# A change to a kernel

A Trainium2 kernel in raw Bass. Each change is traced through the code before it is run; then its result is given, and at the end why.

## The inputs

From the reference program:

~~~python
kernel_name = 'mk_metaformer_d1_conv_nchw512_r2_ff7dfa'
~~~

The reference program's inputs, by name, type and shape:

~~~text
x: float32 [4, 256, 32, 32]
L0_conv_gn_gamma: float32 [256]
L0_conv_gn_beta: float32 [256]
L0_conv_qkv_w: float32 [768, 256, 16]
L0_conv_qkv_b: float32 [768]
L0_conv_proj_w: float32 [256, 256, 5]
L0_conv_proj_b: float32 [256]
~~~

## The kernel

This version passes the check below. Parts that the changes do not touch are left out, as marked.

~~~python
from contextlib import ExitStack
import concourse.bass as bass
from concourse import mybir
F32 = mybir.dt.float32
F16 = mybir.dt.float16
I32 = mybir.dt.int32
ALU = mybir.AluOpType
ACT = mybir.ActivationFunctionType
X = mybir.AxisListType.X
ABSMAX = bass.bass_isa.ReduceOp.absmax
P = 128
NB, T, C = 4, 1024, 256
CT = C // P
HALF = T // 2
TAPS, PTAPS = 16, 5
PH_TAPS = TAPS // 2
# ... lines 17 to 19 left out
PAIRS, TILES = 2, 3
STEPS = PAIRS * NB
# ... lines 22 to 24 left out
SEQW = HALF + PH_TAPS
# ... lines 26 to 31 left out
def build(nc, x_tok, w_qkv, b_qkv, gamma, beta, w_proj, b_proj, ident_in, group_in, ramp_in, out_tok):
    with ExitStack() as ctx:
# ... lines 34 to 45 left out
        arena = sb("arena", [P, 5 * T], F32)
        prob = arena[:, 0:T]
        probT = arena[:, T:5 * T].bitcast(F16).rearrange("p (l s t) -> p l s t", l=2, s=8)
        eo = arena[:, 0:CT * 2 * SEQW].rearrange("p (c r w) -> p c r w", c=CT, r=2)
        diff = arena[:, CT * 2 * SEQW:2 * CT * 2 * SEQW].rearrange("p (d c w) -> p d c w", d=2, c=CT)
# ... lines 51 to 60 left out
        ln = sb("ln", [P, NB, 8, 2], F32)
        st = sb("st", [P, 8, 6], F32)
        gs = sb("gs", [P, CT, 4], F32)
        gn = sb("gn", [P, CT, 4], F32)
# ... lines 65 to 68 left out
        am = sb("am", [P, 8], F32)
# ... lines 70 to 81 left out
        PWN = PAIRS * PTAPS * C
        pws = Wf[:, 0:2 * PWN].bitcast(F32)
        pw = Wf[:, 2 * PWN:4 * PWN].rearrange("p (l a k o) -> p l a k o", l=2, a=PAIRS, k=PTAPS)
        WT = 2 * CT * 3 * PH_TAPS * P
        BUF = 2 * 2 * 8 * C
        pbb = Wf[:, 4 * PWN:4 * PWN + 2 * C].bitcast(F32)
        xf = Wf[:, WT:WT + BUF].bitcast(F32).rearrange("p (n i c) -> p n i c", n=2, i=8)
        base = Wf[:, 2 * WT - BUF // 2:2 * WT + BUF // 2].bitcast(F32).rearrange("p (n i c) -> p n i c", n=2, i=8)
        x1, ob = (Uf[:, q * BUF:(q + 1) * BUF].bitcast(F32).rearrange("p (n i c) -> p n i c", n=2, i=8) for q in range(2))
        small = Uf[:, 2 * BUF:2 * BUF + 2240].bitcast(F32)
        zz = small[:, 0:512].rearrange("p (i c) -> p i c", i=8)
# ... lines 93 to 97 left out
        alpha = sb("alpha", [P, STEPS], F32)
        nmr = sb("nmr", [P, NB, 8], F32)
        pwsc = sb("pwsc", [P, 2], F32)
# ... lines 101 to 104 left out
        names = """par_in pads x_in0 x_in1 z_done zv_done zT_done gstat_done gmm_done ab_done eo_done diff_done uhi_done
            ulo_done ln_sq ln_var gn_var gn_sq ws_in0 ws_in1 wam_done war_done wsc_done wsum_done whi_done wlo_done
# ... lines 107 to 113 stand in the diff
            def __init__(self, eng, name, run, per_run, start=None):
                self.eng, self.sem, self.per_run, self.n = eng, S[name], per_run, 0
                self.start = run * per_run if start is None else start
            def done(self, ins):
                ins.then_inc(self.sem, 1)
                self.n += 1
            def wait(self):
                self.eng.wait_ge(self.sem, self.start + self.n)
            def step(self, ins):
                self.done(ins)
                self.wait()
# ... lines 125 to 132 left out
        def rstd(ch, eng, var, eps, out, sq_asked, sq_done, runs):
# ... lines 134 to 137 left out
            v.tensor_scalar(n, var, eps, None, ALU.add).then_inc(S[sq_asked], 1)
# ... lines 139 to 142 left out
            ch.step(v.tensor_scalar(s, s, -0.5, 1.5, ALU.mult, ALU.add))
            ch.step(v.tensor_tensor(out, q, s, ALU.mult))
        WSTAGES = ("wmax0", "wmax1", "wscale", "wsum0", "wsum1", "wsum2", "wsum3", "w00", "w01", "w10", "w11")
        def tile_weights(m, slots):
            return [(slot, (kind, m)) for slot, kind in zip(slots, WSTAGES)]
        def table(*lists):
            t = {}
            for slot, entry in sorted(sum(lists, []), key=lambda e: e[0]):
                t.setdefault(slot, []).append(entry)
            return t
# ... lines 153 to 175 stand in the diff
            for i in range(8):
# ... lines 177 to 188 stand in the diff
        def wait(eng, name, value):
            if not (is_int(value) and value <= 0):
                eng.wait_ge(S[name], value)
        def pa(n, p):
            return p - 1 if is_int(n) and n % NB == 0 else p
        def ba(n, b):
            return (n - 1) % NB if is_int(n) else b - 1
        block = ctx.enter_context(nc.Block())
        @block.sync
        def _(sp):
# ... lines 199 to 222 left out
            sp.wait_ge(S["conv_done"], 9 * STEPS - 6)
            sp.dma_start(pws, w_proj).then_inc(S["pws_in"], 16)
            sp.dma_start(pbb, b_proj.to_broadcast([P, C])).then_inc(S["pw_in"], 16)
            sp.wait_ge(S["conv_done"], 9 * STEPS - 3)
            for b in range(NB):
                if b >= 2:
                    sp.wait_ge(S["base_done"], b - 1)
                sp.dma_start(xf[:, b % 2, :, :].rearrange("p (j r) c -> p j (r c)", r=2), xv[b]) \
                    .then_inc(S[f"xf_in{b % 2}"], 16)
            for run, (b, i, n) in enumerate(RUNS):
                sp.wait_ge(S["o_done"], run + 1)
                sp.dma_start(ov[b][:, i // 2:(i + n) // 2], ob[:, b % 2, i:i + n, :].rearrange("p (j r) c -> p j (r c)", r=2)) \
                    .then_inc(S[f"out_sent{b % 2}"], 16)
            sp.wait_ge(S["out_sent0"], 16 * 2)
            sp.wait_ge(S["out_sent1"], 16 * 3)
# ... lines 238 to 245 stand in the diff
                    for h in range(int(kind[4]) * SUMS // 4, (int(kind[4]) + 1) * SUMS // 4):
                        c, t = h // (SUMS // CT), h % (SUMS // CT) * SUM_TAPS
                        wait(pool, "wlo_done", PARTS * k + h - 1 if h >= 2 else PARTS * (k - 1) + SUMS)
                        pool.wait_ge(S[f"ws_in{c}"], 16 * (k + 1))
                        g.tensor_tensor(wsum[:, h % 2], wst[:, c, 0, t:t + SUM_TAPS], wst[:, c, 1, t:t + SUM_TAPS],
                                        ALU.add).then_inc(S["wsum_done"], 1)
# ... lines 252 to 257 stand in the diff
                            .then_inc(S["diff_done"], 1)
                    def low(q):
                        if q:
                            pool.wait_ge(S["diff_done"], 2 * k + q)
                            pool.wait_ge(S["ulo_done"], 3 * k + q)
                        pool.wait_ge(S["eo_done"], 4 * k + 2)
                        pool.wait_ge(S["uhi_done"], 3 * k + q + 1)
                        g.tensor_tensor(U[:, 1, :, k, q, 0:SEQW - 1], seq[q], U[:, 0, :, k, q, 0:SEQW - 1],
                                        ALU.subtract).then_inc(S["ulo_done"], 1)
                    if k:
                        low(0)
                    difference(0)
                    difference(1)
                    low(1)
                    low(2)
                if kind == "pads":
                    pool.wait_ge(S["wlo_done"], 6 * PARTS)
                    for p in range(PAIRS):
# ... lines 276 to 285 stand in the diff
                    pool.wait_ge(S["c_z"], k + 1)
                    g.tensor_tensor(base[:, k % 2], base[:, k % 2], pbb[:, :].rearrange("p (o c) -> p o c", o=1)
                                    .to_broadcast([P, 8, C]), ALU.add).then_inc(S["base_done"], 1)
            def amax(run):
                pool.wait_ge(S["yam_done"], run + 1)
                g.tensor_tensor(am[:, 6:7], am[:, 2:3], ramp[:, 1, 1:2], ALU.mult)
                pool.drain()
                g.partition_all_reduce(amr[:, 2:3], am[:, 6:7], P, ABSMAX).then_inc(S["yar_done"], 1)
            pool.wait_ge(S["bam_done"], 1)
            g.partition_all_reduce(amr[:, 1:2], am[:, 1:2], P, ABSMAX).then_inc(S["bar_done"], 1)
            g.memset(eo[:, :, :, 0:LEFT], 0.0).then_inc(S["pads"], 1)
            g.memset(eo[:, :, :, LEFT + HALF:SEQW], 0.0).then_inc(S["pads"], 1)
            for kind in START["gpsimd"]:
# ... lines 299 to 306 stand in the diff
                        amax(3 * n)
                    if i == 12:
                        amax(3 * n + 1)
            step(0, False, 0)
            with pool.Fori(1, NB - 1) as n:
                step(n, True)
            step(NB - 1, True, NB - 1)
            step(NB, True, NB)
            with pool.Fori(NB + 1, STEPS - 1) as n:
                step(n, True)
# ... lines 317 to 335 stand in the diff
                          bias=ab[:, c, 1:2], scale=ab[:, c, 0:1]).then_inc(S["eo_done"], 1)
                if kind == "ln":
                    sqrt("ln_var", "ln_sq", k + 1, 8)
                    act.wait_ge(S["z_nm"], k + 1)
                    for i in range(ZA if k == 0 else 8):
                        a(xs[:, k % 2, i, :], xs[:, k % 2, i, :], ACT.Identity, bias=nmr[:, k, i:i + 1],
                          scale=ln[:, k, i, 1:2]).then_inc(S["z_done"], 1)
                if kind == "gn":
                    sqrt("gn_var", "gn_sq", k + 1, CT)
                    act.wait_ge(S["ab_done"], k + 1)
                    act.wait_ge(S["pads"], 2)
                    wait(act, "ulo_done", 3 * k)
                    wait(act, "diff_done", 2 * k)
                    phase(0)
                    act.wait_ge(S["eo_done"], 4 * k + 2)
                    a(U[:, 0, :, k, 0, 0:SEQW - 1], eo[:, :, 0, 1:SEQW], ACT.Copy).then_inc(S["uhi_done"], 1)
                if kind == "phase":
                    phase(1)
                if kind == "split":
                    for d in range(2):
# ... lines 356 to 361 stand in the diff
                        act.wait_ge(S["conv_done"], 27 + 3 * j + 1 + ("ws", "w0", "w1").index(kind[:2]))
                scale = wsc[:, 0, k:k + 1]
                if kind.startswith("wsum"):
                    for h in range(int(kind[4]) * SUMS // 4, (int(kind[4]) + 1) * SUMS // 4):
                        act.wait_ge(S["wsum_done"], SUMS * k + h + 1)
                        c, t = h // (SUMS // CT), h % (SUMS // CT) * SUM_TAPS
                        a(W[:, j, 0, c, 0, t:t + SUM_TAPS], wsum[:, h % 2], ACT.Copy, scale=scale) \
                            .then_inc(S["whi_done"], 1)
                if kind in ("w00", "w01", "w10", "w11"):
                    q, c = int(kind[1]), int(kind[2])
                    a(W[:, j, 0, c, 1 + q], wst[:, c, q], ACT.Copy, scale=scale).then_inc(S["whi_done"], 1)
            def qk_hi(run, hd, part):
# ... lines 374 to 408 stand in the diff
                        vt = psT[:, :].rearrange("p (s h c) -> p s h c", s=8, h=2)
                        a(vT[:, :, 0, 0:D], vt[:, :, 0, :], ACT.Copy, scale=vscale[:, 0:1]).then_inc(S["vh_done"], 1)
                        a(vT[:, :, 1, D:P], vt[:, :, 1, :], ACT.Copy, scale=vscale[:, 0:1]).then_inc(S["vh_done"], 1)
                    if attn and 1 <= i <= UNITS:
# ... lines 413 to 416 left out
                        a(probT[:, 0, :, u % 4 * P:(u % 4 + 1) * P], psT[:, :].rearrange("p (s t) -> p s t", s=8),
                          ACT.Copy).then_inc(S["ph_done"], 1)
# ... lines 419 to 425 left out
                    if conv and i in (2, 8, 14):
                        j = i // 6
                        act.wait_ge(S["conv_done"], 9 * n + 3 * j + 1)
                        wait(act, "y1_done", 3 * n + j)
                        a(m_sb[:, :], bank[0][:, :], ACT.Identity, bias=qb[:, 3 * p + j:3 * p + j + 1],
                          scale=isc[:, 3 * p + j:3 * p + j + 1]).then_inc(S["m_done"], 1)
# ... lines 432 to 434 left out
                    if attn and i in (5, 9, 13, 17):
# ... lines 436 to 439 left out
                        a(hbuf[R:R + D, 0, :], psV[O:O + D, :], ACT.Copy, scale=2.0 ** -PROB_BITS) \
                            .then_inc(S["ht_done"], 1)
                        act.wait_ge(S["hs_done"], 4 * k + gi + 1)
                        a(H[pa(n, p)][R:R + D, 0, ba(n, b), r, 1:1 + HALF], hbuf[R:R + D, 1, :], ACT.Copy) \
                            .then_inc(S["hh_done"], 1)
# ... lines 445 to 452 stand in the diff
            with act.Fori(1, NB - 1) as n:
                step(n, 0, n, True, True)
            step(NB - 1, 0, NB - 1, True, True, NB - 1)
            step(NB, 1, 0, True, True, NB)
            with act.Fori(NB + 1, STEPS - 1) as n:
                step(n, 1, n - NB, True, True)
            step(STEPS - 1, 1, NB - 1, True, True, STEPS - 1)
            step(STEPS, 2, 0, True, False)
        @block.tensor
        def _(pe):
# ... lines 463 to 469 left out
            def z_transpose(b):
                wait(pe, "eo_done", 4 * b)
# ... lines 472 to 485 left out
            def project(b, i, p):
                q, (j, r) = 8 * b + i, (i // 2, i % 2)
# ... lines 488 to 494 stand in the diff
                elif q < 3:
                    pe.wait_ge(S[("m_done", "y0_done", "y1_done")[q]], 3 * STEPS)
                else:
                    pe.wait_ge(S["pj_used"], q - 2)
                for t in range(PTAPS):
                    d = r + t - 2
                    col = 1 + d // 2 + j * P
                    for hl, wl in ((0, 0), (0, 1), (1, 0)):
                        last = mm(bank[q % 3][:, p * C:(p + 1) * C], H[p][:, hl, b, d % 2, col:col + P],
                                  pw[:, wl, p, t, :], start=(t == 0 and hl + wl == 0),
                                  stop=(t == PTAPS - 1 and hl == 1), skip_group_check=True)
                if p == PAIRS - 1:
                    last.then_inc(S["pj_done"], 1)
# ... lines 508 to 514 stand in the diff
                            group_mean(e)
                    if attn and i in (5, 9, 13, 17):
                        gi = (i - 5) // 4
# ... lines 518 to 526 left out
                                          stop=(s + l == 8))
                        last.then_inc(S["pv_done"], 1)
                    if attn and 1 <= i <= UNITS:
# ... lines 530 to 535 stand in the diff
                        for s in range(8):
                            last = tr(psT[:, s * P:(s + 1) * P], prob[:, s * P:(s + 1) * P], ident[:, :])
                        last.then_inc(S["t_done"], 1)
# ... lines 539 to 549 left out
                    if conv:
                        q = i // 2
                        j, kind = q // 3, q % 3
# ... lines 553 to 560 stand in the diff
                        bb = fresh(b)
                        for t in range(PH_TAPS):
                            for wl, ul in ((0, 0), (0, 1), (1, 0)):
# ... lines 564 to 568 left out
                    if not conv:
                        for kind, e, *tile in LATE.get(i, []):
                            if kind == "tile":
                                project(e, *tile)
                if conv:
# ... lines 574 to 576 left out
                    else:
                        pe.wait_ge(S["eo_done"], 4 * NB)
# ... lines 579 to 594 left out
        def _(dve):
            v = nc.vector
            def layer_norm_stats(ch, src, dst):
                for i in range(8):
                    ch.done(v.bn_stats(st[:, i, :], src[:, i, :]))
                ch.wait()
                for i in range(8):
                    ch.done(v.bn_aggr(dst[:, i, :], st[:, i, :]))
                ch.wait()
            def layer_norm(b):
# ... lines 605 to 611 left out
                if b == 0:
                    dve.wait_ge(S["z_nm"], 1)
                    for i in range(ZA, 8):
                        v.tensor_scalar(xs[:, 0, i, :], xs[:, 0, i, :], ln[:, 0, i, 1:2], nmr[:, 0, i:i + 1], ALU.mult,
                                        ALU.add).then_inc(S["zv_done"], 1)
            group_chains = [Chain(dve, "c_g", b, 19) for b in range(NB)]
            def group_stats(b):
# ... lines 619 to 623 left out
                ch.wait()
                for c in range(CT):
                    ch.done(v.bn_aggr(gs[:, c, 0:2], st[:, 2 * c:2 * c + 2, :].rearrange("p a b -> p (a b)")))
                ch.wait()
                ch.step(v.tensor_tensor(gs[:, :, 2], gs[:, :, 0], gs[:, :, 0], ALU.mult))
                v.tensor_tensor(gs[:, :, 1], gs[:, :, 1], gs[:, :, 2], ALU.add).then_inc(S["gstat_done"], 1)
            def group_norm(b):
# ... lines 631 to 636 left out
                rstd(ch, dve, gn[:, :, 3], 1e-5, gn[:, :, 1], "gn_var", "gn_sq", b + 1)
                ch.step(v.tensor_tensor(gn[:, :, 1], gn[:, :, 1], par[:, 0, :], ALU.mult))
                ch.step(v.tensor_tensor(gn[:, :, 2], gn[:, :, 0], gn[:, :, 1], ALU.mult))
                ch.step(v.tensor_tensor(gn[:, :, 2], par[:, 1, :], gn[:, :, 2], ALU.subtract))
                wait(dve, "eo_done", 4 * b)
                ch.done(v.tensor_scalar(ab[:, :, 0], gn[:, :, 1], usc[:, 0:1], None, ALU.mult))
                v.tensor_scalar(ab[:, :, 1], gn[:, :, 2], usc[:, 0:1], None, ALU.mult).then_inc(S["ab_done"], 1)
                ch.end()
            def weights(kind, m):
                j = m % 3
                if kind in ("wmax0", "wmax1"):
                    c = int(kind[4])
# ... lines 649 to 658 stand in the diff
                        .then_inc(S["wsc_done"], 1)
                    ch.end()
                if kind.startswith("wsum"):
                    for h in range(int(kind[4]) * SUMS // 4, (int(kind[4]) + 1) * SUMS // 4):
                        c, t = h // (SUMS // CT), h % (SUMS // CT) * SUM_TAPS
                        dve.wait_ge(S["whi_done"], PARTS * m + h + 1)
                        v.scalar_tensor_tensor(W[:, j, 1, c, 0, t:t + SUM_TAPS], wsum[:, h % 2],
                                               wsc[:, 0, m:m + 1], W[:, j, 0, c, 0, t:t + SUM_TAPS],
                                               ALU.mult, ALU.subtract).then_inc(S["wlo_done"], 1)
                if kind in ("w00", "w01", "w10", "w11"):
                    q, c = int(kind[1]), int(kind[2])
# ... lines 670 to 676 stand in the diff
                    group_stats(k)
                if kind == "gn":
                    group_norm(k)
                if kind == "low":
# ... lines 681 to 688 stand in the diff
                dve.wait_ge(S["yar_done"], run + 1)
                if j == 0:
# ... lines 691 to 698 left out
            def finish_y(n, p, j):
# ... lines 700 to 702 left out
                v.scalar_tensor_tensor(y[:, HALF:T], bank[2][:, :], isc[:, 3 * p + j:3 * p + j + 1], m_sb[:, :], ALU.mult,
                                       ALU.add).then_inc(S["y1_done"], 1)
                dve.wait_ge(S["y1_done"], 3 * n + j + 1)
                dve.wait_ge(S["y0_done"], 3 * n + j + 1)
                v.tensor_reduce(am[:, 2:3], y[:, :], X, ALU.max, apply_absolute_value=True).then_inc(S["yam_done"], 1)
            def qk_lo(run, hd, runs):
                ch = Chain(dve, "c_k", runs, 3)
                dve.wait_ge(S["qk_hi"], 2 * runs + 2)
                ch.done(v.scalar_tensor_tensor(stack[D:P, hd, 0, :], yqk[0:D, :], ysc[0:D, 0:1], stack[0:D, hd, 0, :],
                                               ALU.mult, ALU.subtract))
                ch.step(v.scalar_tensor_tensor(stack[D:P, hd, 2, :], yqk[D:P, :], ysc[D:P, 0:1], stack[D:P, hd, 1, :],
                                               ALU.mult, ALU.subtract))
# ... lines 715 to 717 left out
            def tile_stats(b, i):
                dve.wait_ge(S["pj_used"], 8 * b + i + 1)
                v.bn_stats(xst[:, b % 2, i, :], x1[:, b % 2, i, :]).then_inc(S["bn_done"], 1)
            def project(b, i):
                q = 8 * b + i
                ch = Chain(dve, "c_x", q, 1)
# ... lines 724 to 729 stand in the diff
                                               ALU.mult, ALU.add))
                v.scalar_tensor_tensor(x, bank[q % 3][:, C:2 * C], alpha[:, NB + b:NB + b + 1], x, ALU.mult, ALU.add) \
                    .then_inc(S["pj_used"], 1)
                ch.end()
# ... lines 734 to 742 stand in the diff
                score, found = tail[:, 0:3, 0:count], tail[:, 3:6, 0:count]
                mark, shl, shr, a1, a2 = (tail[:, 6 + q, 0:count] for q in range(5))
                whole = [taili[:, q, 0:count] for q in range(7)]
                hots = hot[:, 0:count, :]
# ... lines 747 to 762 stand in the diff
                    dve.wait_ge(S["bn_done"], 8 * b + i0 + count)
                    for i in range(i0, i0 + count):
                        ch.done(v.bn_aggr(ln[:, b, i, :], xst[:, b % 2, i, :]))
                    ch.wait()
                if kind == "norm":
# ... lines 768 to 779 stand in the diff
                        ch.step(v.tensor_reduce(tail[:, w, 0:count], hots, X, ALU.max))
                    ch.step(v.tensor_scalar(found, score, -1.0, 16.0, ALU.mult, ALU.add))
                    ch.step(v.scalar_tensor_tensor(found, score, 0.5, found, ALU.is_gt, ALU.mult))
                if kind == "shift":
                    value, by, left, right, both, low_digit, high_digit = whole
                    for q, c in ((mark, 0), (shl, 39), (shr, 40)):
                        ch.done(v.tensor_scalar(q, zz[:, 0:count, c], 0.5, None, ALU.is_gt))
                    ch.done(v.scalar_tensor_tensor(value, found[:, 1, :], 16.0, found[:, 0, :], ALU.mult, ALU.add))
                    ch.step(v.tensor_copy(by, found[:, 2, :]))
                    ch.done(v.tensor_tensor(a1, mark, shl, ALU.mult))
                    ch.done(v.tensor_tensor(left, value, by, ALU.logical_shift_left))
# ... lines 791 to 800 left out
                if kind == "mark":
# ... lines 802 to 804 left out
                    ch.wait()
                    ch.step(v.tensor_scalar(digit, digit, -1.0, None, ALU.add))
                    dve.wait_ge(S["ob_done"], 8 * b + i0 + count)
                    for q, off in enumerate((64, 72)):
                        ch.step(v.tensor_tensor(hots, ramp[:, 1:2, :].to_broadcast([P, count, 16]),
                                                digit[:, q, :].rearrange("p (i o) -> p i o", o=1)
                                                .to_broadcast([P, count, 16]), ALU.is_equal))
                        w = ob[:, b % 2, tiles, off:off + 16]
                        last = v.scalar_tensor_tensor(w, hots, 2.0, w, ALU.mult, ALU.add)
                        if q == 0:
                            ch.step(last)
                        else:
                            last.then_inc(S["o_done"], 1)
                    ch.end()
# ... lines 819 to 826 stand in the diff
                        dve.wait_ge(S["s_done"], 16 * k + u + 1)
                        ch.step(v.reduce_max(smx[:, 0:1], psS[:, :], X))
                        v.tensor_scalar(smx[:, 1:2], smx[:, 0:1], esc[:, hd, 1:2], None, ALU.mult) \
                            .then_inc(S["nb_done"], 1)
                    if attn and i == 0:
                        vt = psT[:, :].rearrange("p (s h c) -> p s h c", s=8, h=2)
                        dve.wait_ge(S["vh_done"], 2 * k + 2)
                        for hd in range(2):
                            v.scalar_tensor_tensor(vT[:, :, hd, D * (1 - hd):D * (2 - hd)], vt[:, :, hd, :], vscale[:, 0:1],
                                                   vT[:, :, hd, D * hd:D * (hd + 1)], ALU.mult, ALU.subtract) \
# ... lines 837 to 856 left out
                    if conv and i in (4, 10, 16):
# ... lines 858 to 860 left out
                        if j == 0:
                            wait(dve, "vt_done", n)
                        else:
                            wait(dve, "qk_hi", 4 * n + 2 * (j - 1))
                        y = yv if j == 0 else yqk
                        v.scalar_tensor_tensor(y[:, 0:HALF], bank[1][:, :], isc[:, 3 * p + j:3 * p + j + 1], m_sb[:, :],
                                               ALU.mult, ALU.add).then_inc(S["y0_done"], 1)
# ... lines 868 to 873 left out
                    if attn and i in (5, 9, 13, 17):
# ... lines 875 to 879 left out
                        v.scalar_tensor_tensor(hbuf[R:R + D, 1, :], psV[R:R + D, :], 2.0 ** -PROB_BITS,
                                               hbuf[R:R + D, 0, :], ALU.mult, ALU.add).then_inc(S["hs_done"], 1)
                        dve.wait_ge(S["hh_done"], 4 * k + gi + 1)
                        v.tensor_tensor(Hb[R:R + D, 1, ba(n, b), r, 1:1 + HALF], hbuf[R:R + D, 1, :],
# ... lines 884 to 892 stand in the diff
            ch = Chain(dve, "c_b", 0, 6)
            ch.done(v.tensor_reduce(am[:, 4:5], par[:, 0, :], X, ALU.max, apply_absolute_value=True))
            ch.step(v.tensor_reduce(am[:, 5:6], par[:, 1, :], X, ALU.max, apply_absolute_value=True))
            v.tensor_scalar(am[:, 1:2], am[:, 4:5], (8.0 * T) ** 0.5, am[:, 5:6], ALU.mult, ALU.add) \
# ... lines 897 to 900 left out
            for kind in START["vector"][1:]:
                extra(kind, 0)
# ... lines 903 to 940 left out
        args.append(nc.dram_tensor(name, a.shape, mybir.dt.from_np(a.dtype), kind="ExternalInput").ap())
# ... lines 942 to 946 left out
~~~

## The check

Each version is built for the chip and then run in the instruction-level simulator with its race detector on. The run must end, and the outputs must be finite and agree with the reference within bounds. A version can fail by a data race, a semaphore race, a deadlock, NaN or inf, wrong values, a read of memory that it has not written, or a refusal by the build. The simulator fills memory that was never written with NaN and refuses most reads of bytes that still belong to an earlier tile.

## Change 1, to the kernel above

~~~diff
--- before.py
+++ after.py
@@ -107,7 +107,7 @@
             bam_done bar_done conv_done m_done y0_done y1_done yam_done yar_done ysc_done
             s_done nb_done e_done pn_done t_done ph_done pl_done pv_done ht_done hs_done hh_done hl_done z_nm bn_done pws_in
             vt_done vh_done vl_done qk_hi qk_done pw_in pwam_done pwar_done pwsc_done pwhi_done pw_done
-            xf_in0 xf_in1 xf_used zf_done base_done pj_done pj_used f_var f_sq f_nm ob_done o_done out_sent0 out_sent1
+            xf_in0 xf_in1 xf_used zf_done base_done pj_done pj_used f_var f_sq f_nm zz_done ob_done o_done out_sent0 out_sent1
             c_a c_b c_g c_m c_w c_u c_y c_s c_k c_x c_f c_p c_z""".split()
         S = {n: sem(n) for n in names}
         class Chain:
@@ -153,23 +153,26 @@
         def batch_input(b, *slots):
             return [(slot, (kind, b)) for slot, kind in zip(slots, ("ln", "zT", "gstat", "gmm", "gn", "phase", "split"))]
         EXTRA = {
-            0: table(batch_input(1, 0, 4, 4, 7, 7, 7, 7), tile_weights(1, (1, 1, 1, 2, 2, 2, 2, 2, 2, 2, 2)),
-                     batch_input(2, 7, 10, 10, 12, 12, 12, 12), tile_weights(2, (8, 8, 8, 9, 9, 9, 9, 9, 9, 9, 9)),
-                     batch_input(3, 12, 14, 14, 16, 16, 16, 16)),
-            3: table(tile_weights(3, (1, 3, 4, 5, 5, 5, 5, 6, 7, 8, 8)), tile_weights(4, (9, 10, 11, 11, 11, 12, 12, 15, 16, 16, 17))),
-            4: table(tile_weights(5, (2, 3, 4, 4, 4, 5, 5, 6, 7, 8, 9)), [(10, ("pads", 0))]),
-            STEPS - 1: {8: [("pwmax", 0)], 11: [("pw", 0)], 15: [("base", 0)]},
+            0: table(batch_input(1, 0, 4, 4, 7, 7, 7, 10), tile_weights(1, (1, 1, 1, 2, 2, 2, 2, 2, 2, 2, 2)),
+                     batch_input(2, 6, 10, 10, 13, 13, 13, 14), tile_weights(2, (8, 8, 8, 9, 9, 9, 9, 9, 9, 9, 9)),
+                     batch_input(3, 11, 15, 15, 16, 16, 16, 17)),
+            3: table(tile_weights(3, (1, 3, 4, 4, 5, 6, 7, 7, 8, 8, 9)), tile_weights(4, (11, 12, 14, 14, 15, 16, 17))),
+            4: table(list(zip((1, 3, 3, 4), [(kind, 4) for kind in WSTAGES[7:]])),
+                     tile_weights(5, (6, 7, 8, 8, 9, 10, 11, 11, 12, 13, 14)), [(15, ("pads", 0))]),
+            STEPS - 1: {8: [("pwmax", 0)], 10: [("pwscale", 0)], 11: [("pw", 0)], 12: [("pw", 1)],
+                        **{15 + q // 2: [("base", 0, 4 * (q // 2)), ("base", 0, 4 * (q // 2) + 2)] for q in (0, 2)}},
         }
-        START = {"vector": ("ln", "wmax0", "wmax1", "gstat", "wscale", "gn", "wsum0", "low", "wsum1", "wsum2", "wsum3",
-                            "w00", "w01", "w10", "w11"),
+        START = {"vector": ("ln", "wmax0", "wmax1", "gstat", "wscale", "gn", "wsum0", "low", "wsum1", "split", "wsum2",
+                            "wsum3", "w00", "w01", "w10", "w11"),
                  "scalar": ("ln", "wsum0", "gn", "wsum1", "phase", "wsum2", "wsum3", "w00", "w01", "split", "w10", "w11"),
-                 "gpsimd": ("wscale", "wsum0", "wsum1", "wsum2", "wsum3", "split")}
+                 "gpsimd": ("wmax1", "wsum0", "wsum1", "wsum2", "wsum3", "split")}
         RUNS = ((0, 0, 8), (1, 0, 8), (2, 0, 8), (3, 0, 4), (3, 4, 4))
         LATE = {}
         def late(slot, kind, b, *more):
             LATE.setdefault(slot, []).append((kind, b) + more)
-        for b, slot in ((1, 1), (2, 8), (3, 14)):
-            late(slot, "base", b)
+        for b, slots in ((1, (1, 2, 3, 3)), (2, (7, 8, 9, 9)), (3, (13, 13, 14, 15))):
+            for q, slot in enumerate(slots):
+                late(slot, "base", b, 2 * q)
         LEFT_OVER = 3
         BESIDE = 3 * 16 - LEFT_OVER
         for b in range(NB):
@@ -177,12 +180,15 @@
                 for p in range(PAIRS):
                     h = 16 * b + 2 * i + p
                     late(h * (UNITS + 1) // BESIDE if h < BESIDE else SLOTS - 1 if b < 3 else SLOTS + i, "tile", b, i, p)
-        late_slots = {"stats": (7, 13, 19, 22, 25), "norm": (8, 14, 19, 22, 25), "ob": (8, 14, 19, 22, 25),
-                      "zz": (9, 15, 20, 22, 25), "find": (9, 15, 20, 23, 25), "shift": (10, 16, 21, 24, 25),
-                      "mark": (11, 17, 21, 24, 25)}
-        for run in range(len(RUNS)):
-            for kind, slots in late_slots.items():
-                late(slots[run], kind, run)
+        late_slots = {"stats": (6, 14, 19, 22, 25), "norm": (6, 14, 19, 22, 25), "zz": (7, 15, 19, 22, 25),
+                      "find": (8, 17, 20, 23, 25), "shift": (11, 18, 21, 23, 25), "mark": (12, 18, 21, 24, 25)}
+        ob_slots = ((7, 8, 9, 10), (15, 16, 16, 17), (19, 19, 19, 19), (22, 22), (25, 25))
+        for run, (_, i0, _) in enumerate(RUNS):
+            for kind in ("stats", "norm", "zz", "find", "shift"):
+                late(late_slots[kind][run], kind, run)
+            for q, slot in enumerate(ob_slots[run]):
+                late(slot, "ob", run, i0 + 2 * q)
+            late(late_slots["mark"][run], "mark", run)
         LAST = max(LATE) + 1
         def is_int(v):
             return isinstance(v, int)
@@ -238,8 +244,8 @@
         @block.gpsimd
         def _(pool):
             g = nc.gpsimd
-            def extra(kind, k):
-                if kind == "wscale":
+            def extra(kind, k, tile=None):
+                if kind == "wmax1":
                     pool.wait_ge(S["wam_done"], k + 1)
                     g.partition_all_reduce(amr[:, 0:1], am[:, 0:1], P, ABSMAX).then_inc(S["war_done"], 1)
                 if kind.startswith("wsum"):
@@ -252,6 +258,8 @@
                 if kind == "split":
                     seq = (eo[:, :, 0, 1:SEQW], diff[:, 0, :, 0:SEQW - 1], diff[:, 1, :, 0:SEQW - 1])
                     def difference(d):
+                        if k in (0, NB - 1):
+                            return
                         pool.wait_ge(S["eo_done"], 4 * (k + 1))
                         wait(pool, "ulo_done", 3 * k)
                         g.tensor_tensor(seq[1 + d], eo[:, :, 1, d:d + SEQW - 1], seq[0], ALU.subtract) \
@@ -276,10 +284,10 @@
                         for e in (0, HW - 1):
                             g.memset(H[p][:, :, :, :, e:e + 1].rearrange("p a b r w -> p (a b r) w"), 0.0) \
                                 .then_inc(S["pads"], 1)
-                if kind == "pw":
+                if kind == "pwscale":
                     pool.wait_ge(S["pwam_done"], 1)
                     g.partition_all_reduce(amr[:, 3:4], am[:, 3:4], P, ABSMAX).then_inc(S["pwar_done"], 1)
-                if kind == "base":
+                if kind == "base" and tile == 6:
                     pool.wait_ge(S["pw_in"], 16)
                     pool.wait_ge(S["zf_done"], 8 * (k + 1))
                     g.tensor_tensor(base[:, k % 2], base[:, k % 2], xf[:, k % 2], ALU.add).then_inc(S["c_z"], 1)
@@ -299,8 +307,8 @@
                 extra(kind, 0)
             def step(n, attn, more=None):
                 for i in range(SLOTS):
-                    for kind, k in EXTRA.get(more, {}).get(i, []):
-                        extra(kind, k)
+                    for entry in EXTRA.get(more, {}).get(i, []):
+                        extra(*entry)
                     if attn and i == 0:
                         amax(3 * n - 1)
                     if i == 6:
@@ -317,19 +325,26 @@
             step(STEPS - 1, True, STEPS - 1)
             amax(3 * STEPS - 1)
             for i in range(LAST):
-                for kind, b, *_ in LATE.get(i, []):
+                for kind, b, *tile in LATE.get(i, []):
                     if kind == "base":
-                        extra(kind, b)
+                        extra(kind, b, *tile)
+                    if kind == "zz":
+                        pool.wait_ge(S["f_nm"], b + 1)
+                        wait(pool, "o_done", b)
+                        run, (b, i0, count) = b, RUNS[b]
+                        for t in range(count):
+                            g.tensor_scalar(zz[:, t, :], x1[:, b % 2, i0 + t, 0:64], ln[:, b, i0 + t, 1:2],
+                                            nmr[:, b, i0 + t:i0 + t + 1], ALU.mult, ALU.add).then_inc(S["zz_done"], 1)
         @block.scalar
         def _(act):
             a = nc.scalar.activation
             def sqrt(asked, done, runs, width):
                 act.wait_ge(S[asked], runs)
                 a(nt[:, 1, 0:width], nt[:, 0, 0:width], ACT.Sqrt).then_inc(S[done], 1)
-            def extra(kind, k):
+            def extra(kind, k, tile=None):
                 j = k % 3
                 if kind in ("pw", "base"):
-                    last_stage(kind, k)
+                    last_stage(kind, k, tile)
                 def phase(r):
                     for c, src in ((0, psS), (1, psT)):
                         a(eo[:, c, r, LEFT:LEFT + HALF], src[:, r * HALF:(r + 1) * HALF], ACT.Identity,
@@ -356,6 +371,8 @@
                         act.wait_ge(S["diff_done"], 2 * k + d + 1)
                         a(U[:, 0, :, k, 1 + d, 0:SEQW - 1], diff[:, d, :, 0:SEQW - 1], ACT.Copy) \
                             .then_inc(S["uhi_done"], 1)
+                    if k == NB - 1:
+                        act.wait_ge(S["ulo_done"], 3 * k + 1)
                 if kind.startswith("wsum") or kind in ("w00", "w01", "w10", "w11"):
                     act.wait_ge(S["wsc_done"], k + 1)
                     if k >= 3:
@@ -374,35 +391,36 @@
                 act.wait_ge(S["ysc_done"], run + 1)
                 R = part * D
                 a(stack[R:R + D, hd, part, :], yqk[R:R + D, :], ACT.Copy, scale=ysc[R:R + D, 0:1]).then_inc(S["qk_hi"], 1)
-            def last_stage(kind, b):
+            def last_stage(kind, b, tile=None):
                 if kind == "pw":
                     act.wait_ge(S["pwsc_done"], 1)
-                    a(pw[:, 0].rearrange("p a k o -> p (a k o)"), pws, ACT.Copy, scale=pwsc[:, 0:1]) \
-                        .then_inc(S["pwhi_done"], 1)
+                    a(pw[:, 0, b].rearrange("p k o -> p (k o)"), pws[:, b * PWN // 2:(b + 1) * PWN // 2], ACT.Copy,
+                      scale=pwsc[:, 0:1]).then_inc(S["pwhi_done"], 1)
                 if kind == "base":
-                    act.wait_ge(S[f"xf_in{b % 2}"], 16 * (b // 2 + 1))
-                    if b == 1:
+                    if tile == 0:
+                        act.wait_ge(S[f"xf_in{b % 2}"], 16 * (b // 2 + 1))
+                    if tile == 0 and b == 1:
                         act.wait_ge(S["conv_done"], 9 * STEPS)
-                    if b >= 2:
+                    if tile == 0 and b >= 2:
                         act.wait_ge(S["pj_used"], 8 * (b - 1))
-                    for i in range(8):
+                    for i in (tile, tile + 1):
                         a(base[:, b % 2, i, :], xf[:, b % 2, i, :], ACT.Identity, bias=nmr[:, b, i:i + 1],
                           scale=ln[:, b, i, 1:2]).then_inc(S["zf_done"], 1)
                 if kind == "norm":
                     sqrt("f_var", "f_sq", b + 1, RUNS[b][2])
                 if kind == "ob":
                     act.wait_ge(S["f_nm"], b + 1)
-                    b, i0, count = RUNS[b]
+                    b = RUNS[b][0]
                     if b >= 2:
                         act.wait_ge(S[f"out_sent{b % 2}"], 16)
-                    for i in range(i0, i0 + count):
+                    for i in (tile, tile + 1):
                         a(ob[:, b % 2, i, :], x1[:, b % 2, i, :], ACT.Identity, bias=nmr[:, b, i:i + 1],
                           scale=ln[:, b, i, 0:1]).then_inc(S["ob_done"], 1)
             def step(n, p, b, attn, conv, more=None):
                 k = n - 1
                 for i in range(SLOTS if conv else LAST):
-                    for kind, e in EXTRA.get(more, {}).get(i, []):
-                        extra(kind, e)
+                    for entry in EXTRA.get(more, {}).get(i, []):
+                        extra(*entry)
                     if attn and i == 0:
                         act.wait_ge(S["vt_done"], k + 1)
                         act.wait_ge(S["ysc_done"], 3 * k + 1)
@@ -445,8 +463,8 @@
                     if conv and i in (13, 14):
                         qk_hi(3 * n + 1, 0, i - 13)
                     if not conv:
-                        for kind, e, *_ in LATE.get(i, []):
-                            last_stage(kind, e)
+                        for entry in LATE.get(i, []):
+                            last_stage(*entry[:3])
             for kind in START["scalar"]:
                 extra(kind, 0)
             step(0, 0, 0, False, True, 0)
@@ -488,7 +506,7 @@
                 if i == 0 and p == 0:
                     pe.wait_ge(S["hl_done"], 4 * (NB + b + 1))
                 if q == 0 and p == 0:
-                    pe.wait_ge(S["pw_done"], 1)
+                    pe.wait_ge(S["pw_done"], PAIRS)
                     pe.wait_ge(S["pads"], 6)
                 if p:
                     pass
@@ -508,7 +526,7 @@
             def step(n, p, b, attn, conv, more=None):
                 k = n - 1
                 for i in range(SLOTS if conv else LAST):
-                    for kind, e in EXTRA.get(more, {}).get(i, []):
+                    for kind, e, *_ in EXTRA.get(more, {}).get(i, []):
                         if kind == "zT":
                             z_transpose(e)
                         if kind == "gmm":
@@ -530,6 +548,7 @@
                         u = i - 1
                         pe.wait_ge(S["pn_done"], 16 * k + u + 1)
                         if u == 0:
+                            pe.wait_ge(S["ulo_done"], 3 * NB)
                             pe.wait_ge(S["vl_done"], 2 * k + 2)
                         else:
                             pe.wait_ge(S["pl_done"], 16 * k + u)
@@ -553,8 +572,10 @@
                         if i % 2 == 0:
                             wait(pe, ("m_done", "y0_done", "y1_done")[kind], 3 * n + j)
                             pe.wait_ge(S["wlo_done"], PARTS * (3 * p + j) + SUMS + 2 * kind - (SUMS // 2 if more == 0 and i == 0 else 0))
-                            if i == 0 or more == 0 and i <= 4:
-                                pe.wait_ge(S["ulo_done"], kind + 1 if more == 0 else 3 * NB)
+                            if more == 0 and i <= 4:
+                                pe.wait_ge(S["ulo_done"], kind + 1)
+                            elif i == 0 and is_int(p) and p == 0:
+                                pe.wait_ge(S["ulo_done"], 3 * n + 3)
                         if more == 0 and i == 1:
                             pe.wait_ge(S["wlo_done"], SUMS)
                         c = i % 2
@@ -649,10 +670,11 @@
                     dve.wait_ge(S[f"ws_in{c}"], 16 * (m + 1))
                     v.tensor_reduce(am[:, 4 + c:5 + c], wst[:, c].rearrange("p s k o -> p (s k o)"), X, ALU.max,
                                     apply_absolute_value=True).then_inc(S["c_m"], 1)
+                if kind == "wmax1":
+                    dve.wait_ge(S["c_m"], 2 * (m + 1))
+                    v.tensor_tensor(am[:, 0:1], am[:, 4:5], am[:, 5:6], ALU.max).then_inc(S["wam_done"], 1)
                 if kind == "wscale":
                     ch = Chain(dve, "c_w", m, 4)
-                    dve.wait_ge(S["c_m"], 2 * (m + 1))
-                    v.tensor_tensor(am[:, 0:1], am[:, 4:5], am[:, 5:6], ALU.max).then_inc(S["wam_done"], 1)
                     dve.wait_ge(S["war_done"], m + 1)
                     pow2(ch, amr[:, 0:1], WK, wsc[:, 0, m:m + 1], wsc[:, 1, m:m + 1])
                     v.tensor_tensor(isc[:, m:m + 1], wsc[:, 1, m:m + 1], usc[:, 1:2], ALU.mult) \
@@ -670,7 +692,13 @@
                     dve.wait_ge(S["whi_done"], PARTS * m + SUMS + 2 * q + c + 1)
                     v.scalar_tensor_tensor(W[:, j, 1, c, 1 + q], wst[:, c, q], wsc[:, 0, m:m + 1],
                                            W[:, j, 0, c, 1 + q], ALU.mult, ALU.subtract).then_inc(S["wlo_done"], 1)
-            def extra(kind, k):
+            def extra(kind, k, tile=None):
+                if kind == "split" and k in (0, NB - 1):
+                    dve.wait_ge(S["eo_done"], 4 * (k + 1))
+                    wait(dve, "ulo_done", 3 * k)
+                    for d in range(2):
+                        v.tensor_tensor(diff[:, d, :, 0:SEQW - 1], eo[:, :, 1, d:d + SEQW - 1], eo[:, :, 0, 1:SEQW],
+                                        ALU.subtract).then_inc(S["diff_done"], 1)
                 if kind == "ln":
                     layer_norm(k)
                 if kind == "gstat":
@@ -681,8 +709,10 @@
                     dve.wait_ge(S["uhi_done"], 1)
                     v.tensor_tensor(U[:, 1, :, 0, 0, 0:SEQW - 1], eo[:, :, 0, 1:SEQW], U[:, 0, :, 0, 0, 0:SEQW - 1],
                                     ALU.subtract).then_inc(S["ulo_done"], 1)
-                if kind in ("pwmax", "pw"):
+                if kind in ("pwmax", "pwscale"):
                     last_stage(kind, k)
+                if kind == "pw":
+                    proj_low(k)
                 weights(kind, k)
             def scale_y(run, j, n):
                 ch = Chain(dve, ("c_u", "c_y")[j > 0], n if j == 0 else 2 * n + j - 1, 4 if j == 0 else 5)
@@ -724,6 +754,7 @@
                 if i == 0:
                     dve.wait_ge(S["base_done"], b + 1)
                     wait(dve, "ob_done", 8 * (b - 1))
+                    wait(dve, "zz_done", 8 * (b - 1))
                 dve.wait_ge(S["pj_done"], q + 1)
                 x = x1[:, b % 2, i, :]
                 ch.step(v.scalar_tensor_tensor(x, bank[q % 3][:, 0:C], alpha[:, b:b + 1], base[:, b % 2, i, :],
@@ -734,9 +765,14 @@
                 if q:
                     tile_stats((q - 1) // 8, (q - 1) % 8)
             def run_results(run):
-                return 37 + 2 * RUNS[run][2]
+                return 37 + RUNS[run][2]
             chains = [Chain(dve, "c_f", None, run_results(run), sum(run_results(q) for q in range(run)))
                       for run in range(len(RUNS))]
+            def proj_low(p):
+                dve.wait_ge(S["pwhi_done"], p + 1)
+                v.scalar_tensor_tensor(pw[:, 1, p].rearrange("p k o -> p (k o)"), pws[:, p * PWN // 2:(p + 1) * PWN // 2],
+                                       pwsc[:, 0:1], pw[:, 0, p].rearrange("p k o -> p (k o)"), ALU.mult, ALU.subtract) \
+                    .then_inc(S["pw_done"], 1)
             def last_stage(kind, run):
                 ch, (b, i0, count) = chains[run], RUNS[run]
                 tiles, stats = slice(i0, i0 + count), ln[:, b, i0:i0 + count]
@@ -747,16 +783,12 @@
                 if kind == "pwmax":
                     dve.wait_ge(S["pws_in"], 16)
                     v.tensor_reduce(am[:, 3:4], pws, X, ALU.max, apply_absolute_value=True).then_inc(S["pwam_done"], 1)
-                if kind == "pw":
+                if kind == "pwscale":
                     cp = Chain(dve, "c_p", 0, 4)
                     dve.wait_ge(S["pwar_done"], 1)
                     pow2(cp, amr[:, 3:4], PK, pwsc[:, 0:1], pwsc[:, 1:2])
                     v.tensor_scalar(alpha[:, :], vsc[:, :], pwsc[:, 1:2], None, ALU.mult).then_inc(S["pwsc_done"], 1)
                     cp.end()
-                    dve.wait_ge(S["pwhi_done"], 1)
-                    v.scalar_tensor_tensor(pw[:, 1].rearrange("p a k o -> p (a k o)"), pws, pwsc[:, 0:1],
-                                           pw[:, 0].rearrange("p a k o -> p (a k o)"), ALU.mult, ALU.subtract) \
-                        .then_inc(S["pw_done"], 1)
                 if kind == "stats":
                     if run == len(RUNS) - 1:
                         tile_stats(b, 7)
@@ -768,12 +800,8 @@
                     rstd(ch, dve, stats[:, :, 1], 1e-5, stats[:, :, 1], "f_var", "f_sq", run + 1)
                     ch.step(v.scalar_tensor_tensor(nmr[:, b, tiles], stats[:, :, 0], -1.0, stats[:, :, 1], ALU.mult, ALU.mult))
                     v.tensor_scalar(stats[:, :, 0], stats[:, :, 1], 1.0, None, ALU.add).then_inc(S["f_nm"], 1)
-                if kind == "zz":
-                    for i in range(count):
-                        ch.done(v.tensor_scalar(zz[:, i, :], x1[:, b % 2, i0 + i, 0:64], ln[:, b, i0 + i, 1:2],
-                                                nmr[:, b, i0 + i:i0 + i + 1], ALU.mult, ALU.add))
-                    ch.wait()
                 if kind == "find":
+                    dve.wait_ge(S["zz_done"], 8 * b + i0 + count)
                     for w, off in enumerate((32, 40, 48)):
                         ch.step(v.scalar_tensor_tensor(hots, zz[:, 0:count, off:off + 16], 0.5,
                                                        ramp[:, 0:1, :].to_broadcast([P, count, 16]), ALU.is_gt, ALU.mult))
@@ -819,8 +847,8 @@
             def step(n, p, b, attn, conv, more=None):
                 k = n - 1
                 for i in range(SLOTS if conv else LAST):
-                    for kind, e in EXTRA.get(more, {}).get(i, []):
-                        extra(kind, e)
+                    for entry in EXTRA.get(more, {}).get(i, []):
+                        extra(*entry)
                     if attn and i < UNITS:
                         u, hd = i, i // 8
                         ch = Chain(dve, "c_s", 16 * k + u, 2)
@@ -884,9 +912,9 @@
                                         Hb[R:R + D, 0, ba(n, b), r, 1:1 + HALF], ALU.subtract).then_inc(S["hl_done"], 1)
                     if not conv:
                         for kind, e, *tile in LATE.get(i, []):
-                            if kind != "tile":
+                            if kind not in ("tile", "base", "ob", "zz"):
                                 last_stage(kind, e)
-                            elif tile[1] == PAIRS - 1:
+                            elif kind == "tile" and tile[1] == PAIRS - 1:
                                 project(e, tile[0])
             extra("ln", 0)
             dve.wait_ge(S["par_in"], 96)
~~~

### Trace

1. The hunks in order.
 - `names`: adds `zz_done`.
 - `EXTRA`/`START`/`LATE`: new slots for batches, weights, `pads`, `pw`, `base`, `ob`; adds `pwscale`, a DVE `split`, pool `wmax1`.
 - Pool: all-reduce moves to `wmax1`; `difference` is skipped for k 0 and 3; `pwscale`; `base` only at tile 6; `zz` moves here.
 - ACT: `pw` by halves, `base` and `ob` by two tiles, a wait on `ulo_done` for k = 3.
 - PE: `pw_done` 2; `ulo_done` waits changed.
 - DVE: `wmax1` takes the max; `split`; `proj_low`; `zz` removed; `run_results` 37 + count; `zz_done` waits.

2. Does `diff_done` mix increments of two engines? DVE makes 1 and 2 (k = 0), Pool 3 to 6, DVE 7 and 8. Pool at k = 1 first waits `ulo_done` 3; its own `low(2)` at k = 0 waited `diff_done` 2. DVE at k = 3 waits `ulo_done` 9, made after Pool's `low(2)` of k = 2, which follows `diff_done` 6. Every handover is ordered.

3. May DVE overwrite `diff` at k = 3 while ACT still copies k = 2? DVE waits only `ulo_done` 9. Pool's `low(2)` at k = 2 waits `uhi_done` 3*2+2+1 = 9, the last ACT copy of `diff`. Both readers are behind that wait. The `eo` pads are covered as well: ACT waited `pads` 2 before `eo_done`.

4. START. DVE runs `wsum0, low, wsum1, split`. `split` waits `eo_done` 4, given by ACT after `wsum1, phase`. ACT's `wsum1` needs Pool sums, whose reuse waits need only DVE's earlier `wlo_done`. No circle. ACT's later `split` waits `diff_done` 1 and 2 from DVE; Pool `low(1)` gets `uhi_done` 2 there.

5. Step 0 extras. Splits are at 10, 14, 17. ACT `gn` k = 2 at 13 wants `ulo_done` 6 (Pool slot 10); k = 3 at 16 wants 9 (Pool slot 14). zT(2) at 10 wants `eo_done` 8 (phase at 7); zT(3) at 15 wants 12 (phase at 13). DVE split k = 3 at 17 wants `eo_done` 16 (ACT slot 16). All producers come earlier. ln(2) at 6 now precedes gn(1) at 7 on DVE and ACT alike, so the sqrt handshakes pair up.

6. PE dropped the `ulo_done` 12 wait at i = 0 of step 1; it now waits 3n+3 = 6 there, 9, then 12 at step 3. Batch n's U is complete at 3n+3, and steps 4 to 7 follow PE's earlier wait of 12. The dropped wait also protected the arena. `prob` is floats 0..1023, over `eo` (0..2*2*SEQW-1). Its exp writer is ACT, which after split k = 3 has waited `diff_done` 8 and `ulo_done` 10: DVE's differences and Pool's `low(0)`, the last outside readers of `eo`. `probT` covers the rest of `eo` and `diff`; ACT writes `probT[:, 0]` after `t_done`, DVE writes `probT[:, 1]` after `ph_done`, and PE waits `ulo_done` 3*NB = 12 before the u = 0 transposes. That includes Pool's `low(2)` read of `diff`. Both aliases are closed.

7. Weights. Tile 3: wmax 1, 3; scale 4; last part 9. Tile 4 takes seven stages to slot 17 in step 3 and `WSTAGES[7:]`, four stages, at 1, 3, 3, 4 in step 4: all eleven. Tile 5 starts at 6, wsum3 at 11, w00 and w01 by 12, w11 at 14. PE wants tile 5 sums at i = 12, two parts at 14, four at 16: met. ACT's reuse waits: tile 3 wants conv 28, 29, 30, reached at slots 1, 3, 5; tile 4 wants 31 to 33, by slot 11. For tiles 1 to 5, `am[4:6]` is overwritten only after DVE waited `war_done` in the preceding `wscale`, and that wait implies the max had read them. Pool's all-reduce at `wmax1` follows DVE's max of the same slot. At step 3 slot 12 it comes before `amax`, and DVE's extras also open the slot. `pads` at 15 wants 6*PARTS, reached at 14.

8. Projection weights. Pool `pwscale` at 10 follows `pwam_done` at 8. ACT makes pair 0 and 1 at 11 and 12: `pws` halves are PWN/2 = 1280 floats, `pw[:, 0, b]` is 5*256 = 1280. DVE waits `pwhi_done` 1, 2; PE waits `pw_done` 2. `alpha` reads `vsc` at slot 10 instead of 11; the writer of `vsc` lies in omitted lines of `scale_y`, whose j = 0 run follows `amax(3*n)` of slot 6. The printed lines show no conflict.

9. Base. For b = 0 the dictionary gives slot 15: tiles 0, 2 and slot 16: 4, 6. Pool acts at tile 6 with `zf_done` 8. Later batches: tiles at (1,2,3,3), (7,8,9,9), (13,13,14,15). Waits stand at tile 0 only, and ACT is strict FIFO by the Trainium skill's queue description, so later tiles start behind them. b = 2 needs `pj_used` 8. With BESIDE 45 and UNITS + 1 = 17, h = 15 is at slot 5; b = 3 needs 16, h = 31 at 11. Both precede 7 and 13.

10. Stats for run 0 at slot 6: `bn_done` 8 needs `project` of q = 8, DVE's h = 17 at 17*17//45 = 6, inserted before the stats entries. Run 1 at 14 has h = 33 at 12; run 2 at 19 has slot 18; run 3 at 22 has tile 4 at 22; run 4 stats tile 7 itself. Marks at 12, 18, 21, 24, 25 end before the next run's stats at 14, 19, 22, 25, so the shared `c_f` segments do not interleave. The chain loses exactly count results with `zz`, and 37 + 2*count became 37 + count; `bn_aggr` supplies the remaining count.

11. `zz` on Pool. Is x1 ready, and zz free? It waits `f_nm` run+1, after all x1 tiles and statistics, and `o_done` run, after the previous run's last reader of zz. The DVE reader waits 8*b+i0+count = 8, 16, 24, 28, 32, the exact totals. Does project(b) overwrite x1 too early? It waits `zz_done` 8*(b-1): 8 for b = 2, 16 for b = 3. Zz run 1 at 15 wants `o_done` 1, mark at 12; run 2 at 19 wants mark at 18; run 3 wants 21; run 4 wants 24. All operands are SBUF, legal for GpSimd as the Trainium skill has it (no PSUM). Each Q7 core works on its own partitions, so no cross-core hazard arises. zz overlays U, but `f_nm` follows projections that PE issued after the last convolution, and matmuls complete in program order.

12. `ob` by pairs: slots give four pairs for runs 0 to 2 and two for runs 3 and 4, so `ob_done` totals are 8, 16, 24, 28, 32. Each call waits `f_nm` and, for b >= 2, `out_sent`. `project(3)` at 18 wants `ob_done` 16, finished at 17. Marks come no earlier than the last pair. Tuple forms match: `entry[:3]` on ACT, `*_` on PE, and the DVE filter excludes `base`, `ob`, `zz`.

13. No fault found. The riskiest access is the overwrite of `eo` and `diff` by `prob`/`probT` in step 1. ACT's `act.wait_ge(S["ulo_done"], 3 * k + 1)` and PE's `pe.wait_ge(S["ulo_done"], 3 * NB)` close it. What remains is the effect of moved slots on omitted lines. The forecast is a pass.

Verdict before the run: it passes the check (chance of passing: 85 in 100).

### Result

The version passed the check.

## Why change 1 passed

A near version failed with a data race:

~~~text
RaceCondition: Single-core race (core 0)
WRITE(arena) without proper synchronization with prior op READ(arena) which is Pool instruction #59, but this WRITE is only synchronized with Pool instructions through #58.
Prior Instruction I-243 :  PL TensorTensor wait:S[uhi_done]>=10 out=[dt.float16@U_set+17160:[[24960, 128], [6240, 2], [1, 519]]] in=[dt.float32@arena_set+1:[[5120, 128], [1040, 2], [1, 519]], dt.float16@U_set+4680:[[24960, 128], [6240, 2], [1, 519]]] op=AluOpType.subtract  update:S[ulo_done]++1
[cut]
~~~

From that version to this one (the hunks that bear on the fault; 13 others are left out):

~~~diff
--- before.py
+++ after.py
@@ -371,4 +372,6 @@
                         a(U[:, 0, :, k, 1 + d, 0:SEQW - 1], diff[:, d, :, 0:SEQW - 1], ACT.Copy) \
                             .then_inc(S["uhi_done"], 1)
+                    if k == NB - 1:
+                        act.wait_ge(S["ulo_done"], 3 * k + 1)
                 if kind.startswith("wsum") or kind in ("w00", "w01", "w10", "w11"):
                     act.wait_ge(S["wsc_done"], k + 1)
~~~

The easiest break is batch 3's last Pool read of `eo`, in `low(0)`, followed by reuse of that arena memory by `prob` in step 1. `prob` is floats 0 to 1023 and `eo` starts at float 0.

Before the change, Pool issued `difference(0)` and `difference(1)` after `low(0)`. ACT's `diff_done` waits in `split` therefore named a later Pool instruction. For k = 3 the differences now run on DVE, so `diff_done` 7 and 8 say nothing about `low(0)`.

The near version made that move without a replacement. The message names the read as a Pool subtract with `uhi_done>=10` from `arena_set+1`: that is 3*3 + 0 + 1, `eo[:, :, 0, 1:SEQW]`, so `low(0)` of k = 3. The write was synchronized with Pool only through #58, one short of #59. The message does not name the writer; it is likely ACT's exp into `prob`.

This version adds `act.wait_ge(S["ulo_done"], 3 * k + 1)` under `if k == NB - 1`, which is 10, the completion of `low(0)`. PE's `pe.wait_ge(S["ulo_done"], 3 * NB)` before the u = 0 transposes covers the later reads of `diff` against `probT`; the printed hunk does not touch it.

The deciding rule comes from code and message: a wait on a compute instruction's increment covers that instruction, the earlier compute of its engine and what that engine had waited for, but not another engine's work that it had not waited for.

The trace in hindsight. The forecast was right. Step 6 decided it: it saw that the dropped wait also guarded the arena and closed the aliases with `ulo_done` 10 and 12, naming `low(0)` as a reader. One statement is false: step 3, "DVE waits only `ulo_done` 9"; DVE also waits `eo_done` 4*(3+1) = 16 there. That `prob` is written by ACT in step 6, and the order of `vsc` against `alpha` in step 8, rested on left-out lines. The pass settles for the simulator the doubt about moved slots meeting omitted lines; no message bears on the chip.

To carry over. When a producer moves to another engine, check which earlier reads on its old engine the consumers' waits also covered, and find the wait that now names those reads before aliased memory is rewritten.
